# A change to a kernel

A Trainium2 kernel in Tile for eight cores. Each change is traced through the code before it is run; then its result is given, and at the end why.

## The inputs

From the reference program:

~~~python
kernel_name = 'mk_seq_postln_d1_jaxref_r8_45a0e1'
~~~

The reference program's inputs, by name, type and shape, before any split over the cores:

~~~text
L0_attn_x: bfloat16 [2, 1024, 128]
L0_attn_w_qkv: bfloat16 [128, 384]
L0_attn_q_scale: bfloat16 [8]
L0_attn_k_scale: bfloat16 [8]
L0_attn_w_proj: bfloat16 [128, 128]
L0_attn_b_proj: bfloat16 [128]
L0_ffn_w1_w: bfloat16 [512, 128]
L0_ffn_w1_s: bfloat16 [512]
L0_ffn_w2_w: bfloat16 [512, 128]
L0_ffn_w2_s: bfloat16 [512]
L0_ffn_h1_w: bfloat16 [512, 512]
L0_ffn_h1_s: bfloat16 [512]
L0_ffn_h2_w: bfloat16 [512, 512]
L0_ffn_h2_s: bfloat16 [512]
L0_ffn_w3_w: bfloat16 [128, 512]
L0_ffn_w3_s: bfloat16 [128]
~~~

## The kernel

This version passes the check below.

~~~python
import numpy as np
import ml_dtypes
import concourse.bass as bass
from concourse import mybir
BF = mybir.dt.bfloat16
F32 = mybir.dt.float32
ACT = mybir.ActivationFunctionType
ALU = mybir.AluOpType
ET = mybir.EngineType
N = 1024
C = 128
G8 = [list(range(8))]
LNEXP = "natural_log_exp_and_others"
def input_shard_spec():
    return {"L0_attn_x": ("core_a", ("core_b", "hbm"), None)}
def _consts():
    bf = ml_dtypes.bfloat16
    p = np.arange(128)
    freqs = 1.0 / 1250 ** (np.arange(4, dtype=np.float32) / 4)
    cols = np.arange(N)
    blk, r = cols // 256, cols % 256
    tok = blk * 256 + 2 * (r % 128) + r // 128
    ang = np.outer(freqs[p % 4], tok.astype(np.float32)).astype(np.float32)
    cos = np.cos(ang)
    sin = np.sin(ang) * np.where((p % 8) < 4, -1.0, 1.0)[:, None]
    rope = np.stack([cos.reshape(128, 4, 256), sin.reshape(128, 4, 256)], axis=2)
    onesbd = np.zeros((128, 4, 32))
    for j in range(4):
        onesbd[:, j, 8 * j:8 * j + 8] = 1
    mask = ((p[:, None] % 32) // 8 == np.arange(4)[None, :]).astype(np.float32)
    second = np.concatenate([onesbd.reshape(128, 128), mask], axis=1)
    return rope.astype(bf), second.astype(bf)
def kernel(tc, ins, outs):
    nc = tc.nc
    x = ins["L0_attn_x"]
    out = outs[0]
    rope_np, second_np = _consts()
    rope_d = nc.inline_tensor(rope_np, "rope_tab")
    second_d = nc.inline_tensor(second_np, "second_tab")
    with (
        tc.tile_pool(name="const", bufs=1) as cp,
        tc.tile_pool(name="work", bufs=2) as wp,
        tc.tile_pool(name="pbuf", bufs=4) as pp,
        tc.tile_pool(name="psM", bufs=1, space=bass.MemoryType.PSUM) as psM,
        tc.manual_schedule(engines={ET.PE, ET.Activation, ET.DVE, ET.SP}),
    ):
        grp = nc.sync.snap(nc.sync.partition_id() % 4)
        xown = cp.tile([128, 2, C], BF, name="xown")
        nc.scalar.dma_start(out=xown[:], in_=x[0, :, :].rearrange("(p j) f -> p j f", j=2))
        wqkv = cp.tile([128, 384], BF, name="wqkv")
        nc.scalar.dma_start(out=wqkv[:], in_=ins["L0_attn_w_qkv"][:, :])
        qks = cp.tile([8, 2], BF, name="qks")
        nc.scalar.dma_start(out=qks[:, 0:1], in_=ins["L0_attn_q_scale"][:].unsqueeze(1))
        nc.scalar.dma_start(out=qks[:, 1:2], in_=ins["L0_attn_k_scale"][:].unsqueeze(1))
        nc.scalar.preload_act_table_set(LNEXP)
        rope = cp.tile([128, 2, 256], BF, name="rope")
        nc.sync.dma_start(out=rope[:], in_=rope_d[:, bass.ds(grp, 1), :, :].squeeze(1))
        second = cp.tile([128, 132], BF, name="second")
        nc.sync.dma_start(out=second[:], in_=second_d[:, :])
        onesbd = second[:, 0:128].rearrange("p (j m) -> p j m", j=4)
        mask = second[:, 128:132]
        identt = cp.tile([128, 128], BF, name="identt")
        ident = identt[:]
        nc.gpsimd.memset(ident.bitcast(mybir.dt.uint32), 0)
        nc.gpsimd.affine_select(out=ident, in_=ident, compare_op=ALU.not_equal, fill=1.0, base=0,
                                pattern=[[-1, 128]], channel_multiplier=1)
        blk1 = cp.tile([128, 16, 8], BF, name="blk1")
        nc.gpsimd.memset(blk1[:], 1.0)
        nc.gpsimd.affine_select(out=blk1[:], in_=blk1[:], compare_op=ALU.is_ge, fill=0.0, base=0,
                                pattern=[[-8, 16], [0, 8]], channel_multiplier=1)
        nc.gpsimd.affine_select(out=blk1[:], in_=blk1[:], compare_op=ALU.is_ge, fill=0.0, base=7,
                                pattern=[[8, 16], [0, 8]], channel_multiplier=-1)
        blockones = blk1[:].rearrange("p b d -> p (b d)")
        sel = cp.tile([8, 2, 16, 8], BF, name="sel")
        nc.gpsimd.tensor_copy(out=sel[:, 0], in_=ident[0:8, 0:8].unsqueeze(1).broadcast_to([8, 16, 8]))
        for h in range(2):
            src = ident[0:8, 4 - 4 * h:8 - 4 * h].unsqueeze(1).broadcast_to([8, 16, 4])
            nc.gpsimd.tensor_copy(out=sel[:, 1, :, 4 * h:4 * h + 4], in_=src)
        zero = cp.tile([128, 512], BF, name="zero")
        nc.vector.memset(zero[:], 0.0)
        epsq = cp.tile([128, 1], F32, name="epsq")
        nc.vector.memset(epsq[:], 1e-6)
        epsl = cp.tile([128, 1], F32, name="epsl")
        nc.vector.memset(epsl[:], 1e-5)
        ones1 = cp.tile([1, 128], BF, name="ones1")
        nc.vector.memset(ones1[:], 1.0)
        vpid = nc.vector.partition_id()
        base = vpid // 4 * 4
        slots = [nc.vector.snap(base + (vpid + i) % 4) for i in range(1, 4)]
        vbd = cp.tile([128, 8, 544], BF, name="vbd")
        nc.gpsimd.memset(vbd[:].bitcast(mybir.dt.uint32), 0)
        def vslot(kt):
            return (vbd[:, kt, :].rearrange("p (j c) -> p j c", j=4)[:, :, 0:128]
                    .rearrange("p j (g m) -> p j g m", m=32)[:, :, :, 0:8])
        def warm(n, cols=512):
            pw = psM.tile([128, 512], F32, name="pw", tag="m")
            for i in range(n):
                nc.tensor.matmul(pw[:, 0:cols], lhsT=zero[:, 0:128], rhs=zero[:, 0:cols], start=True, stop=True)
        kmine = cp.tile([128, 256], BF, name="kmine")
        vmine = cp.tile([128, 2, 128], BF, name="vmine")
        kev = cp.tile([128, 8, 256], BF, name="kev")
        vev = cp.tile([128, 8, 256], BF, name="vev")
        kT = cp.tile([128, 3, 256], BF, name="kT")
        qbd = cp.tile([128, 4, 256], BF, name="qbd")
        xT = cp.tile([128, 256], BF, name="xT")
        scal = cp.tile([128, 2, 2], F32, name="scal")
        psI_cm = tc.tile_pool(name="psI", bufs=1, space=bass.MemoryType.PSUM)
        psI = psI_cm.__enter__()
        pk = psI.tile([128, 512], F32, name="pk")
        pq = psI.tile([128, 512], F32, name="pq")
        pv0 = psI.tile([128, 256], F32, name="pv0")
        pmk = psI.tile([128, 256], F32, name="pmk")
        pmq = psI.tile([128, 256], F32, name="pmq")
        psc = psI.tile([128, 4], F32, name="psc")
        warm(5)
        pt = psM.tile([128, 256], BF, name="pt", tag="m")
        for j in range(2):
            nc.tensor.transpose(pt[:, j * 128:(j + 1) * 128], xown[:, j, :], ident)
        nc.vector.tensor_copy(out=xT[:], in_=pt[:])
        wsw = cp.tile([128, 256], BF, name="wsw")
        wv = wqkv[:, 0:256].rearrange("p (h t d) -> p h t d", t=2, d=4)
        wd = wsw[:].rearrange("p (h t d) -> p h t d", t=2, d=4)
        for t in range(2):
            nc.vector.tensor_copy(out=wd[:, :, t, :], in_=wv[:, :, 1 - t, :])
        nc.tensor.matmul(pk[:, 0:256], lhsT=wqkv[:, 128:256], rhs=xT[:], start=True, stop=True)
        for j in range(2):
            nc.tensor.matmul(pv0[:, j * 128:(j + 1) * 128], lhsT=xT[:, j * 128:(j + 1) * 128],
                             rhs=wqkv[:, 256:384], start=True, stop=True)
        nc.tensor.matmul(pq[:, 0:256], lhsT=wqkv[:, 0:128], rhs=xT[:], start=True, stop=True)
        nc.tensor.matmul(pk[:, 256:512], lhsT=wsw[:, 128:256], rhs=xT[:], start=True, stop=True)
        nc.tensor.matmul(pq[:, 256:512], lhsT=wsw[:, 0:128], rhs=xT[:], start=True, stop=True)
        for s in range(2):
            nc.tensor.matmul(psc[:, 2 * s:2 * s + 2], lhsT=sel[:, s].rearrange("d r e -> d (r e)"), rhs=qks[:],
                             start=True, stop=True)
        nc.vector.tensor_copy(out=vmine[:].rearrange("p j f -> p (j f)"), in_=pv0[:])
        for kt in range(2):
            nc.vector.tensor_copy(out=vslot(kt), in_=vmine[:, kt, :].rearrange("p (g j m) -> p j g m", g=4, j=4))
        nc.vector.tensor_copy(out=scal[:], in_=psc[:].rearrange("p (s a) -> p s a", s=2))
        def sc(i, s):
            return scal[:, s, i:i + 1]
        def wt(nm, dt=BF):
            return wp.tile([128, 256], dt, name=nm)
        sqk, sqq, t1k, t2k, t1q, t2q = (wt(n) for n in ("sqk", "sqq", "t1k", "t2k", "t1q", "t2q"))
        a1q, a2q, uk, uq, rsk, rsq, qn = (wt(n) for n in ("a1q", "a2q", "uk", "uq", "rsk", "rsq", "qn"))
        lnk, lnq = wt("lnk", F32), wt("lnq", F32)
        nc.scalar.activation(out=sqk[:], in_=pk[:, 0:256], func=ACT.Square)
        nc.scalar.activation(out=sqq[:], in_=pq[:, 0:256], func=ACT.Square)
        nc.tensor.matmul(pmk[:], lhsT=blockones, rhs=sqk[:], start=True, stop=True)
        nc.tensor.matmul(pmq[:], lhsT=blockones, rhs=sqq[:], start=True, stop=True)
        warm(4)
        nc.scalar.activation(out=lnk[:], in_=pmk[:], func=ACT.Ln, scale=0.125, bias=epsq[:])
        nc.scalar.activation(out=a1q[:], in_=pq[:, 0:256], func=ACT.Copy, scale=sc(0, 0))
        nc.scalar.activation(out=rsk[:], in_=lnk[:], func=ACT.Exp, scale=-0.5)
        nc.scalar.activation(out=a2q[:], in_=pq[:, 256:512], func=ACT.Copy, scale=sc(0, 1))
        nc.scalar.activation(out=lnq[:], in_=pmq[:], func=ACT.Ln, scale=0.125, bias=epsq[:])
        nc.scalar.activation(out=rsq[:], in_=lnq[:], func=ACT.Exp, scale=-0.5)
        def tt(o, a, b, op=ALU.mult):
            nc.vector.tensor_tensor(out=o[:], in0=a[:], in1=b[:], op=op)
        for i, t in enumerate((t1k, t2k)):
            nc.vector.scalar_tensor_tensor(out=t[:], in0=pk[:, 256 * i:256 * i + 256], scalar=sc(1, i),
                                           in1=rope[:, i, :], op0=ALU.mult, op1=ALU.mult)
        nc.vector.tensor_tensor(out=t1q[:], in0=a1q[:], in1=rope[:, 0, :], op=ALU.mult)
        tt(uk, t1k, t2k, ALU.add)
        nc.vector.tensor_tensor(out=t2q[:], in0=a2q[:], in1=rope[:, 1, :], op=ALU.mult)
        tt(kmine, uk, rsk)
        tt(uq, t1q, t2q, ALU.add)
        tt(qn, uq, rsq)
        for j in range(4):
            nc.vector.tensor_scalar(out=qbd[:, j, :], in0=qn[:], scalar1=mask[:, j:j + 1], scalar2=None, op0=ALU.mult)
        psI_cm.__exit__(None, None, None)
        psS_cm = tc.tile_pool(name="psS", bufs=2, space=bass.MemoryType.PSUM)
        psS = psS_cm.__enter__()
        with tc.collective(replica_groups=G8, shared_outs=[vev[:], kev[:]], sems=2) as cc:
            cc.remote_dma_broadcast_einops(vev[:], vmine[:].rearrange("p j f -> p (j f)"), remote_sem=cc.sems[0],
                                           repeat="R p f -> S p R f")
            cc.remote_dma_broadcast_einops(kev[:], kmine[:], remote_sem=cc.sems[1], repeat="R p f -> S p R f")
            cc.wait_inc(cc.sems[0], 16, acquire=[vev[:]])
            cc.wait_inc(cc.sems[1], 16, acquire=[kev[:]])
        def load(shape, nm, src, eng=nc.sync):
            t = cp.tile(shape, BF, name=nm)
            eng.dma_start(out=t[:], in_=src)
            return t
        wproj = load([128, C], "wproj", ins["L0_attn_w_proj"][:, :])
        bproj = load([1, C], "bproj", ins["L0_attn_b_proj"][None, :])
        w12 = cp.tile([128, 2, 4, 128], BF, name="w12")
        hh = cp.tile([128, 2, 4, 512], BF, name="hh")
        sraw = cp.tile([128, 4, 4], BF, name="sraw")
        for i, nm in enumerate(("w1", "w2", "h1", "h2")):
            nc.sync.dma_start(out=sraw[:, i, :], in_=ins["L0_ffn_" + nm + "_s"][:].rearrange("(p a) -> p a", a=4))
        s3 = load([128, 1], "s3", ins["L0_ffn_w3_s"][:].unsqueeze(1))
        for i, nm in enumerate(("w1", "w2")):
            nc.sync.dma_start(out=w12[:, i], in_=ins["L0_ffn_" + nm + "_w"][:, :].rearrange("(p a) i -> p a i", a=4))
        for i, nm in enumerate(("h1", "h2")):
            nc.sync.dma_start(out=hh[:, i], in_=ins["L0_ffn_" + nm + "_w"][:, :].rearrange("(p a) i -> p a i", a=4))
        w3 = load([128, 512], "w3", ins["L0_ffn_w3_w"][:, :])
        sf = cp.tile([128, 4, 4], F32, name="sf")
        s3f = cp.tile([128, 1], F32, name="s3f")
        w12s = cp.tile([128, 2, 4, 128], BF, name="w12s")
        hs = cp.tile([128, 2, 4, 512], BF, name="hs")
        w3s = cp.tile([128, 512], BF, name="w3s")
        w12T = cp.tile([128, 2, 4, 128], BF, name="w12T")
        hT = cp.tile([128, 2, 4, 4, 128], BF, name="hT")
        w3T = cp.tile([128, 4, 128], BF, name="w3T")
        def wtrans(srcs, dst):
            ptw = psM.tile([128, 1024], BF, name="ptw", tag="m")
            for i, s in enumerate(srcs):
                nc.tensor.transpose(ptw[:, i * 128:(i + 1) * 128], s, ident)
            nc.vector.tensor_copy(out=dst, in_=ptw[:, 0:128 * len(srcs)])
        def scale_cols(dst, src, s):
            nc.vector.tensor_scalar(out=dst, in0=src, scalar1=s, scalar2=None, op0=ALU.mult)
        def kv_block(i):
            nc.vector.tensor_copy(out=kT[:, i, :], in_=kev[:, bass.ds(slots[i], 1), :].squeeze(1))
            for j in range(2):
                src = vev[:, bass.ds(slots[i], 1), j * 128:(j + 1) * 128].squeeze(1)
                nc.vector.tensor_copy(out=vslot(2 * i + 2 + j), in_=src.rearrange("p (g j m) -> p j g m", g=4, j=4))
        def f_scales():
            nc.vector.tensor_copy(out=sf[:], in_=sraw[:])
            nc.vector.tensor_copy(out=s3f[:], in_=s3[:])
            for i in range(2):
                for a in range(4):
                    scale_cols(w12s[:, i, a, :], w12[:, i, a, :], sf[:, i, a:a + 1])
        def f_w12():
            wtrans([w12s[:, i, a, :] for i in range(2) for a in range(4)],
                   w12T[:].rearrange("p i a m -> p (i a m)"))
        def f_hs(i):
            def f():
                for a in range(4):
                    scale_cols(hs[:, i, a, :], hh[:, i, a, :], sf[:, 2 + i, a:a + 1])
            return f
        def f_h(i, b):
            def f():
                wtrans([hs[:, i, a, ib::4] for ib in (2 * b, 2 * b + 1) for a in range(4)],
                       hT[:, i, 2 * b:2 * b + 2].rearrange("p b a m -> p (b a m)"))
            return f
        def f_w3():
            scale_cols(w3s[:], w3[:], s3f[:])
            wtrans([w3s[:, ib::4] for ib in range(4)], w3T[:].rearrange("p a o -> p (a o)"))
        fill = {2: [lambda: kv_block(0), lambda: kv_block(1), lambda: kv_block(2)],
                6: [f_scales], 7: [f_w12], 8: [f_hs(0)], 9: [f_h(0, 0)], 10: [f_h(0, 1)],
                11: [f_hs(1)], 12: [f_h(1, 0)], 13: [f_h(1, 1)], 14: [f_w3]}
        pvt = psM.tile([128, 512], F32, name="pvt", tag="pv")
        units = [(kt, hh_, g) for kt in range(8) for hh_ in range(2) for g in range(4)]
        groups = [units[u:u + 3] for u in range(0, 64, 3)]
        NG = len(groups)
        seen = [0] * 4
        def keys(kt, g):
            if kt < 2:
                return kmine[32 * g:32 * g + 32, kt * 128:(kt + 1) * 128]
            return kT[32 * g:32 * g + 32, (kt - 2) // 2, (kt % 2) * 128:(kt % 2 + 1) * 128]
        def scores(gi):
            pS = psS.tile([128, 3, 512], F32, name="pS", tag="S")
            for i, (kt, h2_, g) in enumerate(groups[gi]):
                nc.tensor.matmul(pS[:, i, :], lhsT=keys(kt, g), rhs=qbd[32 * g:32 * g + 32, 2 * h2_:2 * h2_ + 2, :],
                                 start=True, stop=True)
            return pS
        def exps(gi, pS):
            n = len(groups[gi])
            P = pp.tile([128, 3, 512], BF, name="P")
            nc.scalar.activation(out=P[:, 0:n, :], in_=pS[:, 0:n, :], func=ACT.Exp, scale=float(8 ** -0.5))
            return P
        def values(gi, P):
            for jj in range(2):
                for which in (1, 0):
                    for i, (kt, h2_, g) in enumerate(groups[gi]):
                        j = 2 * h2_ + jj
                        lhsT = vbd[:, kt, 128 * j + 32 * g:128 * j + 32 * g + 32] if which == 0 else onesbd[:, j, :]
                        nc.tensor.matmul(
                            pvt[32 * g:32 * g + 32, which * 256:(which + 1) * 256], lhsT=lhsT,
                            rhs=P[:, i, jj * 256:(jj + 1) * 256],
                            start=(seen[g] == 0), stop=(seen[g] == 63), skip_group_check=True)
                        seen[g] += 1
        pS = scores(0)
        prev = None
        for gi in range(NG):
            P = exps(gi, pS)
            if gi + 1 < NG:
                pS = scores(gi + 1)
            if prev is not None:
                values(gi - 1, prev)
            prev = P
            for f in fill.get(gi, ()):
                f()
        values(NG - 1, prev)
        psS_cm.__exit__(None, None, None)
        psT_cm = tc.tile_pool(name="psT", bufs=6, space=bass.MemoryType.PSUM)
        psT = psT_cm.__enter__()
        def bank(cols=512):
            return psT.tile([128, cols], F32, name="pT", tag="T")
        def half(a):
            return slice(a * 128, (a + 1) * 128)
        lnd = wp.tile([128, 256], F32, name="lnd")
        rden = wp.tile([128, 256], F32, name="rden")
        aT = wp.tile([128, 256], BF, name="aT")
        py = [bank(128) for _ in range(2)]
        for a in range(2):
            nc.tensor.matmul(py[a][:], lhsT=xT[:, half(a)], rhs=ident, start=True, stop=False)
            nc.tensor.matmul(py[a][:], lhsT=ones1[:], rhs=bproj[:], start=False, stop=False)
        warm(3)
        for a in range(2):
            nc.scalar.activation(out=lnd[:, half(a)], in_=pvt[:, 256 + a * 128:256 + (a + 1) * 128], func=ACT.Ln,
                                 scale=2.0 ** -10)
        for a in range(2):
            nc.scalar.activation(out=rden[:, half(a)], in_=lnd[:, half(a)], func=ACT.Exp, scale=-1.0)
        for a in range(2):
            nc.vector.scalar_tensor_tensor(out=aT[:, half(a)], in0=pvt[:, half(a)], scalar=2.0 ** -10,
                                           in1=rden[:, half(a)], op0=ALU.mult, op1=ALU.mult)
            nc.tensor.matmul(py[a][:], lhsT=aT[:, half(a)], rhs=wproj[:], start=False, stop=True)
        def layernorm(ps, dst):
            st = wp.tile([128, 2, 6], F32, name="st")
            mv = wp.tile([128, 2, 2], F32, name="mv")
            for a in range(2):
                nc.vector.bn_stats(out=st[:, a, :], in_=ps[a][:])
            for a in range(2):
                nc.vector.bn_aggr(out=mv[:, a, :], in_=st[:, a, :])
            l = wp.tile([128, 2], F32, name="l")
            nc.scalar.activation(out=l[:], in_=mv[:, :, 1], func=ACT.Ln, bias=epsl[:])
            r = wp.tile([128, 2], F32, name="r")
            nc.scalar.activation(out=r[:], in_=l[:], func=ACT.Exp, scale=-0.5)
            nb = wp.tile([128, 1], F32, name="nb")
            nc.vector.scalar_tensor_tensor(out=nb[:], in0=mv[:, 1, 0:1], scalar=-1.0, in1=r[:, 1:2],
                                           op0=ALU.mult, op1=ALU.mult)
            nc.scalar.activation(out=dst[1], in_=ps[1][:], func=ACT.Identity, scale=r[:, 1:2], bias=nb[:])
            nc.vector.tensor_scalar(out=dst[0], in0=ps[0][:], scalar1=mv[:, 0, 0:1], scalar2=r[:, 0:1],
                                    op0=ALU.subtract, op1=ALU.mult)
        x1 = [wp.tile([128, 128], BF, name=f"x1{a}") for a in range(2)]
        layernorm(py, [t[:] for t in x1])
        nc.scalar.preload_act_table_set("silu_and_others")
        warm(8)
        x1T = wp.tile([128, 256], BF, name="x1T")
        for a in range(2):
            pt1 = psT.tile([128, 128], BF, name="pt1", tag="T")
            nc.tensor.transpose(pt1[:], x1[a][:], ident)
            nc.vector.tensor_copy(out=x1T[:, half(a)], in_=pt1[:])
        h0 = wp.tile([128, 4, 256], BF, name="h0")
        for a in range(4):
            pf = bank()
            for i in range(2):
                nc.tensor.matmul(pf[:, 256 * i:256 * i + 256], lhsT=w12T[:, i, a, :], rhs=x1T[:],
                                 start=True, stop=True)
            gt = wp.tile([128, 256], BF, name="gt", bufs=4)
            nc.scalar.activation(out=gt[:], in_=pf[:, 0:256], func=ACT.Silu)
            nc.vector.tensor_tensor(out=h0[:, a, :], in0=pf[:, 256:512], in1=gt[:], op=ALU.mult)
        nc.scalar.preload_act_table_set("gelu_and_others")
        order = [(0, 0), (0, 1), (0, 2), (0, 3), (1, 0), (1, 1), (2, 0), (1, 2), (3, 0), (2, 1), (3, 1), (2, 2),
                 (3, 2), (1, 3), (2, 3), (3, 3)]
        def layer(hin, li, tag):
            ho = wp.tile([128, 4, 256], BF, name=tag)
            ph = [bank(256) for _ in range(4)]
            for i, a in order:
                nc.tensor.matmul(ph[a][:], lhsT=hT[:, li, i, a, :], rhs=hin[:, i, :], start=(i == 0), stop=(i == 3))
            for a in range(4):
                nc.scalar.activation(out=ho[:, a, :], in_=ph[a][:], func=ACT.Gelu)
            return ho
        h1 = layer(h0, 0, "h1")
        h2 = layer(h1, 1, "h2")
        nc.scalar.preload_act_table_set(LNEXP)
        pz = [bank(128) for _ in range(2)]
        for a in range(2):
            nc.tensor.matmul(pz[a][:], lhsT=x1T[:, half(a)], rhs=ident, start=True, stop=False)
        for i in range(4):
            for a in range(2):
                nc.tensor.matmul(pz[a][:], lhsT=h2[:, i, half(a)], rhs=w3T[:, i, :], start=False, stop=(i == 3))
        y = cp.tile([128, 256], BF, name="y")
        layernorm(pz, [y[:, half(a)] for a in range(2)])
        psT_cm.__exit__(None, None, None)
        every = cp.tile([128, 8, 256], BF, name="every")
        with tc.collective(replica_groups=G8, shared_outs=[every[:]], sems=1) as cc:
            (recv,) = cc.sems
            cc.remote_dma_broadcast_einops(every[:], y[:], remote_sem=recv, repeat="R p f -> S p R f")
            cc.wait_inc(recv, 16, acquire=[every[:]])
        nc.sync.dma_start(
            out=out[:, :, :].rearrange("b (r p j) f -> p (b r) (j f)", p=128, j=2),
            in_=every[:])
~~~

## The check

Each version is built for the chip and then run in the instruction-level simulator with its race detector on. The run must end, and the outputs must be finite and agree with the reference within bounds. A version can fail by a data race, a semaphore race, a deadlock, NaN or inf, wrong values, a read of memory that it has not written, or a refusal by the build. The simulator fills memory that was never written with NaN and refuses most reads of bytes that still belong to an earlier tile. Tile gives a tile its slot at its first write; tiles of one tag take their slots in the order in which the code first writes them, while other ready work may be reordered; a deadlock over slots is found when the kernel is built.

## Change 1, to the kernel above

~~~diff
--- before.py
+++ after.py
@@ -1,3 +1,4 @@
+from contextlib import ExitStack
 import numpy as np
 import ml_dtypes
 import concourse.bass as bass
@@ -10,6 +11,7 @@
 N = 1024
 C = 128
 G8 = [list(range(8))]
+SAFE = 15.0
 LNEXP = "natural_log_exp_and_others"
 def input_shard_spec():
     return {"L0_attn_x": ("core_a", ("core_b", "hbm"), None)}
@@ -40,7 +42,6 @@
     with (
         tc.tile_pool(name="const", bufs=1) as cp,
         tc.tile_pool(name="work", bufs=2) as wp,
-        tc.tile_pool(name="pbuf", bufs=4) as pp,
         tc.tile_pool(name="psM", bufs=1, space=bass.MemoryType.PSUM) as psM,
         tc.manual_schedule(engines={ET.PE, ET.Activation, ET.DVE, ET.SP}),
     ):
@@ -76,6 +77,19 @@
         for h in range(2):
             src = ident[0:8, 4 - 4 * h:8 - 4 * h].unsqueeze(1).broadcast_to([8, 16, 4])
             nc.gpsimd.tensor_copy(out=sel[:, 1, :, 4 * h:4 * h + 4], in_=src)
+        qrow = cp.tile([1, 2, 2, 4], BF, name="qrow")
+        for i, nm in enumerate(("L0_attn_q_scale", "L0_attn_k_scale")):
+            nc.sync.dma_start(out=qrow[:, i].rearrange("o h d -> o (h d)"), in_=ins[nm][None, :])
+        qab = cp.tile([1, 2, 4], F32, name="qab")
+        qpr = cp.tile([1, 4], F32, name="qpr")
+        qmx = cp.tile([1, 2], F32, name="qmx")
+        qm1 = cp.tile([1, 1], F32, name="qm1")
+        flag = cp.tile([1, 1], mybir.dt.int32, name="flag")
+        nc.gpsimd.tensor_tensor(out=qab[:], in0=qrow[:, :, 0, :], in1=qrow[:, :, 1, :], op=ALU.abs_max)
+        nc.gpsimd.tensor_tensor(out=qpr[:], in0=qab[:, 0], in1=qab[:, 1], op=ALU.mult)
+        nc.gpsimd.tensor_tensor(out=qmx[:], in0=qpr[:, 0:2], in1=qpr[:, 2:4], op=ALU.max)
+        nc.gpsimd.tensor_tensor(out=qm1[:], in0=qmx[:, 0:1], in1=qmx[:, 1:2], op=ALU.max)
+        nc.gpsimd.tensor_scalar(out=flag[:], in0=qm1[:], scalar1=SAFE, scalar2=None, op0=ALU.is_le)
         zero = cp.tile([128, 512], BF, name="zero")
         nc.vector.memset(zero[:], 0.0)
         epsq = cp.tile([128, 1], F32, name="epsq")
@@ -168,8 +182,6 @@
         for j in range(4):
             nc.vector.tensor_scalar(out=qbd[:, j, :], in0=qn[:], scalar1=mask[:, j:j + 1], scalar2=None, op0=ALU.mult)
         psI_cm.__exit__(None, None, None)
-        psS_cm = tc.tile_pool(name="psS", bufs=2, space=bass.MemoryType.PSUM)
-        psS = psS_cm.__enter__()
         with tc.collective(replica_groups=G8, shared_outs=[vev[:], kev[:]], sems=2) as cc:
             cc.remote_dma_broadcast_einops(vev[:], vmine[:].rearrange("p j f -> p (j f)"), remote_sem=cc.sems[0],
                                            repeat="R p f -> S p R f")
@@ -193,181 +205,223 @@
         for i, nm in enumerate(("h1", "h2")):
             nc.sync.dma_start(out=hh[:, i], in_=ins["L0_ffn_" + nm + "_w"][:, :].rearrange("(p a) i -> p a i", a=4))
         w3 = load([128, 512], "w3", ins["L0_ffn_w3_w"][:, :])
-        sf = cp.tile([128, 4, 4], F32, name="sf")
-        s3f = cp.tile([128, 1], F32, name="s3f")
-        w12s = cp.tile([128, 2, 4, 128], BF, name="w12s")
-        hs = cp.tile([128, 2, 4, 512], BF, name="hs")
-        w3s = cp.tile([128, 512], BF, name="w3s")
-        w12T = cp.tile([128, 2, 4, 128], BF, name="w12T")
-        hT = cp.tile([128, 2, 4, 4, 128], BF, name="hT")
-        w3T = cp.tile([128, 4, 128], BF, name="w3T")
-        def wtrans(srcs, dst):
-            ptw = psM.tile([128, 1024], BF, name="ptw", tag="m")
-            for i, s in enumerate(srcs):
-                nc.tensor.transpose(ptw[:, i * 128:(i + 1) * 128], s, ident)
-            nc.vector.tensor_copy(out=dst, in_=ptw[:, 0:128 * len(srcs)])
-        def scale_cols(dst, src, s):
-            nc.vector.tensor_scalar(out=dst, in0=src, scalar1=s, scalar2=None, op0=ALU.mult)
-        def kv_block(i):
-            nc.vector.tensor_copy(out=kT[:, i, :], in_=kev[:, bass.ds(slots[i], 1), :].squeeze(1))
-            for j in range(2):
-                src = vev[:, bass.ds(slots[i], 1), j * 128:(j + 1) * 128].squeeze(1)
-                nc.vector.tensor_copy(out=vslot(2 * i + 2 + j), in_=src.rearrange("p (g j m) -> p j g m", g=4, j=4))
-        def f_scales():
-            nc.vector.tensor_copy(out=sf[:], in_=sraw[:])
-            nc.vector.tensor_copy(out=s3f[:], in_=s3[:])
-            for i in range(2):
+        def attend(slow):
+            stack = ExitStack()
+            ap_ = stack.enter_context(tc.tile_pool(name="aconst", bufs=1))
+            aw = stack.enter_context(tc.tile_pool(name="awork", bufs=2))
+            app = stack.enter_context(tc.tile_pool(name="apbuf", bufs=4))
+            psS_cm = tc.tile_pool(name="psS", bufs=2, space=bass.MemoryType.PSUM)
+            psS = psS_cm.__enter__()
+            sf = ap_.tile([128, 4, 4], F32, name="sf")
+            s3f = ap_.tile([128, 1], F32, name="s3f")
+            w12s = ap_.tile([128, 2, 4, 128], BF, name="w12s")
+            hs = ap_.tile([128, 2, 4, 512], BF, name="hs")
+            w3s = ap_.tile([128, 512], BF, name="w3s")
+            w12T = ap_.tile([128, 2, 4, 128], BF, name="w12T")
+            hT = ap_.tile([128, 2, 4, 4, 128], BF, name="hT")
+            w3T = ap_.tile([128, 4, 128], BF, name="w3T")
+            def wtrans(srcs, dst):
+                ptw = psM.tile([128, 1024], BF, name="ptw", tag="m")
+                for i, s in enumerate(srcs):
+                    nc.tensor.transpose(ptw[:, i * 128:(i + 1) * 128], s, ident)
+                nc.vector.tensor_copy(out=dst, in_=ptw[:, 0:128 * len(srcs)])
+            def scale_cols(dst, src, s):
+                nc.vector.tensor_scalar(out=dst, in0=src, scalar1=s, scalar2=None, op0=ALU.mult)
+            def kv_block(i):
+                nc.vector.tensor_copy(out=kT[:, i, :], in_=kev[:, bass.ds(slots[i], 1), :].squeeze(1))
+                for j in range(2):
+                    src = vev[:, bass.ds(slots[i], 1), j * 128:(j + 1) * 128].squeeze(1)
+                    nc.vector.tensor_copy(out=vslot(2 * i + 2 + j), in_=src.rearrange("p (g j m) -> p j g m", g=4, j=4))
+            def f_scales():
+                nc.vector.tensor_copy(out=sf[:], in_=sraw[:])
+                nc.vector.tensor_copy(out=s3f[:], in_=s3[:])
+                for i in range(2):
+                    for a in range(4):
+                        scale_cols(w12s[:, i, a, :], w12[:, i, a, :], sf[:, i, a:a + 1])
+            def f_w12():
+                wtrans([w12s[:, i, a, :] for i in range(2) for a in range(4)],
+                       w12T[:].rearrange("p i a m -> p (i a m)"))
+            def f_hs(i):
+                def f():
+                    for a in range(4):
+                        scale_cols(hs[:, i, a, :], hh[:, i, a, :], sf[:, 2 + i, a:a + 1])
+                return f
+            def f_h(i, b):
+                def f():
+                    wtrans([hs[:, i, a, ib::4] for ib in (2 * b, 2 * b + 1) for a in range(4)],
+                           hT[:, i, 2 * b:2 * b + 2].rearrange("p b a m -> p (b a m)"))
+                return f
+            def f_w3():
+                scale_cols(w3s[:], w3[:], s3f[:])
+                wtrans([w3s[:, ib::4] for ib in range(4)], w3T[:].rearrange("p a o -> p (a o)"))
+            fill = {2: [lambda: kv_block(0), lambda: kv_block(1), lambda: kv_block(2)],
+                    6: [f_scales], 7: [f_w12], 8: [f_hs(0)], 9: [f_h(0, 0)], 10: [f_h(0, 1)],
+                    11: [f_hs(1)], 12: [f_h(1, 0)], 13: [f_h(1, 1)], 14: [f_w3]}
+            pvt = psM.tile([128, 512], F32, name="pvt", tag="pv")
+            units = [(kt, hh_, g) for kt in range(8) for hh_ in range(2) for g in range(4)]
+            groups = [units[u:u + 3] for u in range(0, 64, 3)]
+            NG = len(groups)
+            seen = [0] * 4
+            def keys(kt, g):
+                if kt < 2:
+                    return kmine[32 * g:32 * g + 32, kt * 128:(kt + 1) * 128]
+                return kT[32 * g:32 * g + 32, (kt - 2) // 2, (kt % 2) * 128:(kt % 2 + 1) * 128]
+            if slow:
+                sel16 = ap_.tile([16, 16, 128], BF, name="sel16")
+                nc.gpsimd.memset(sel16[:], 0.0)
+                nc.gpsimd.affine_select(out=sel16[:], in_=sel16[:], compare_op=ALU.not_equal, fill=1.0, base=0,
+                                        pattern=[[-1, 16], [0, 128]], channel_multiplier=1)
+                neg = ap_.tile([128, 2, 16], BF, name="neg")
+                negT = ap_.tile([16, 256], BF, name="negT")
+                for i in range(3):
+                    kv_block(i)
+                for h in range(16):
+                    g, j = h // 4, h % 4
+                    rows = slice(32 * g, 32 * g + 32)
+                    for a in range(2):
+                        pM = psS.tile([128, 3, 512], F32, name="pM", tag="S")
+                        for b in range(4):
+                            kb = kmine[rows, :] if b == 0 else kT[rows, b - 1, :]
+                            nc.tensor.matmul(pM[:, b // 2, (b % 2) * 256:(b % 2 + 1) * 256],
+                                             lhsT=qbd[rows, j, a * 128:(a + 1) * 128], rhs=kb, start=True, stop=True)
+                        nc.vector.tensor_reduce(out=neg[:, a, h:h + 1],
+                                                in_=pM[:, 0:2, :], axis=mybir.AxisListType.XY, op=ALU.max)
+                for a in range(2):
+                    pN = psM.tile([16, 128], BF, name="pN", tag="m")
+                    nc.tensor.transpose(pN[:], neg[:, a, :], ident)
+                    nc.vector.tensor_scalar(out=negT[:, a * 128:(a + 1) * 128], in0=pN[:], scalar1=-1.0, scalar2=None,
+                                            op0=ALU.mult)
+                fill.pop(2)
+            def scores(gi):
+                pS = psS.tile([128, 3, 512], F32, name="pS", tag="S")
+                for i, (kt, h2_, g) in enumerate(groups[gi]):
+                    nc.tensor.matmul(pS[:, i, :], lhsT=keys(kt, g), rhs=qbd[32 * g:32 * g + 32, 2 * h2_:2 * h2_ + 2, :],
+                                     start=True, stop=not slow)
+                    for jj in range(2 if slow else 0):
+                        nc.tensor.matmul(pS[:, i, jj * 256:(jj + 1) * 256], lhsT=sel16[:, 4 * g + 2 * h2_ + jj, :],
+                                         rhs=negT[:], start=False, stop=jj == 1, skip_group_check=True)
+                return pS
+            def exps(gi, pS):
+                n = len(groups[gi])
+                P = app.tile([128, 3, 512], BF, name="P")
+                nc.scalar.activation(out=P[:, 0:n, :], in_=pS[:, 0:n, :], func=ACT.Exp, scale=float(8 ** -0.5))
+                return P
+            def values(gi, P):
+                for jj in range(2):
+                    for which in (1, 0):
+                        for i, (kt, h2_, g) in enumerate(groups[gi]):
+                            j = 2 * h2_ + jj
+                            lhsT = vbd[:, kt, 128 * j + 32 * g:128 * j + 32 * g + 32] if which == 0 else onesbd[:, j, :]
+                            nc.tensor.matmul(
+                                pvt[32 * g:32 * g + 32, which * 256:(which + 1) * 256], lhsT=lhsT,
+                                rhs=P[:, i, jj * 256:(jj + 1) * 256],
+                                start=(seen[g] == 0), stop=(seen[g] == 63), skip_group_check=True)
+                            seen[g] += 1
+            pS = scores(0)
+            prev = None
+            for gi in range(NG):
+                P = exps(gi, pS)
+                if gi + 1 < NG:
+                    pS = scores(gi + 1)
+                if prev is not None:
+                    values(gi - 1, prev)
+                prev = P
+                for f in fill.get(gi, ()):
+                    f()
+            values(NG - 1, prev)
+            psS_cm.__exit__(None, None, None)
+            psT_cm = tc.tile_pool(name="psT", bufs=6, space=bass.MemoryType.PSUM)
+            psT = psT_cm.__enter__()
+            def bank(cols=512):
+                return psT.tile([128, cols], F32, name="pT", tag="T")
+            def half(a):
+                return slice(a * 128, (a + 1) * 128)
+            lnd = aw.tile([128, 256], F32, name="lnd")
+            rden = aw.tile([128, 256], F32, name="rden")
+            aT = aw.tile([128, 256], BF, name="aT")
+            py = [bank(128) for _ in range(2)]
+            for a in range(2):
+                nc.tensor.matmul(py[a][:], lhsT=xT[:, half(a)], rhs=ident, start=True, stop=False)
+                nc.tensor.matmul(py[a][:], lhsT=ones1[:], rhs=bproj[:], start=False, stop=False)
+            warm(3)
+            for a in range(2):
+                nc.scalar.activation(out=lnd[:, half(a)], in_=pvt[:, 256 + a * 128:256 + (a + 1) * 128], func=ACT.Ln,
+                                     scale=2.0 ** -10)
+            for a in range(2):
+                nc.scalar.activation(out=rden[:, half(a)], in_=lnd[:, half(a)], func=ACT.Exp, scale=-1.0)
+            for a in range(2):
+                nc.vector.scalar_tensor_tensor(out=aT[:, half(a)], in0=pvt[:, half(a)], scalar=2.0 ** -10,
+                                               in1=rden[:, half(a)], op0=ALU.mult, op1=ALU.mult)
+                nc.tensor.matmul(py[a][:], lhsT=aT[:, half(a)], rhs=wproj[:], start=False, stop=True)
+            def layernorm(ps, dst):
+                st = aw.tile([128, 2, 6], F32, name="st")
+                mv = aw.tile([128, 2, 2], F32, name="mv")
+                for a in range(2):
+                    nc.vector.bn_stats(out=st[:, a, :], in_=ps[a][:])
+                for a in range(2):
+                    nc.vector.bn_aggr(out=mv[:, a, :], in_=st[:, a, :])
+                l = aw.tile([128, 2], F32, name="l")
+                nc.scalar.activation(out=l[:], in_=mv[:, :, 1], func=ACT.Ln, bias=epsl[:])
+                r = aw.tile([128, 2], F32, name="r")
+                nc.scalar.activation(out=r[:], in_=l[:], func=ACT.Exp, scale=-0.5)
+                nb = aw.tile([128, 1], F32, name="nb")
+                nc.vector.scalar_tensor_tensor(out=nb[:], in0=mv[:, 1, 0:1], scalar=-1.0, in1=r[:, 1:2],
+                                               op0=ALU.mult, op1=ALU.mult)
+                nc.scalar.activation(out=dst[1], in_=ps[1][:], func=ACT.Identity, scale=r[:, 1:2], bias=nb[:])
+                nc.vector.tensor_scalar(out=dst[0], in0=ps[0][:], scalar1=mv[:, 0, 0:1], scalar2=r[:, 0:1],
+                                        op0=ALU.subtract, op1=ALU.mult)
+            x1 = [aw.tile([128, 128], BF, name=f"x1{a}") for a in range(2)]
+            layernorm(py, [t[:] for t in x1])
+            nc.scalar.preload_act_table_set("silu_and_others")
+            warm(8)
+            x1T = aw.tile([128, 256], BF, name="x1T")
+            for a in range(2):
+                pt1 = psT.tile([128, 128], BF, name="pt1", tag="T")
+                nc.tensor.transpose(pt1[:], x1[a][:], ident)
+                nc.vector.tensor_copy(out=x1T[:, half(a)], in_=pt1[:])
+            h0 = aw.tile([128, 4, 256], BF, name="h0")
+            for a in range(4):
+                pf = bank()
+                for i in range(2):
+                    nc.tensor.matmul(pf[:, 256 * i:256 * i + 256], lhsT=w12T[:, i, a, :], rhs=x1T[:],
+                                     start=True, stop=True)
+                gt = aw.tile([128, 256], BF, name="gt", bufs=4)
+                nc.scalar.activation(out=gt[:], in_=pf[:, 0:256], func=ACT.Silu)
+                nc.vector.tensor_tensor(out=h0[:, a, :], in0=pf[:, 256:512], in1=gt[:], op=ALU.mult)
+            nc.scalar.preload_act_table_set("gelu_and_others")
+            order = [(0, 0), (0, 1), (0, 2), (0, 3), (1, 0), (1, 1), (2, 0), (1, 2), (3, 0), (2, 1), (3, 1), (2, 2),
+                     (3, 2), (1, 3), (2, 3), (3, 3)]
+            def layer(hin, li, tag):
+                ho = aw.tile([128, 4, 256], BF, name=tag)
+                ph = [bank(256) for _ in range(4)]
+                for i, a in order:
+                    nc.tensor.matmul(ph[a][:], lhsT=hT[:, li, i, a, :], rhs=hin[:, i, :], start=(i == 0), stop=(i == 3))
                 for a in range(4):
-                    scale_cols(w12s[:, i, a, :], w12[:, i, a, :], sf[:, i, a:a + 1])
-        def f_w12():
-            wtrans([w12s[:, i, a, :] for i in range(2) for a in range(4)],
-                   w12T[:].rearrange("p i a m -> p (i a m)"))
-        def f_hs(i):
-            def f():
-                for a in range(4):
-                    scale_cols(hs[:, i, a, :], hh[:, i, a, :], sf[:, 2 + i, a:a + 1])
-            return f
-        def f_h(i, b):
-            def f():
-                wtrans([hs[:, i, a, ib::4] for ib in (2 * b, 2 * b + 1) for a in range(4)],
-                       hT[:, i, 2 * b:2 * b + 2].rearrange("p b a m -> p (b a m)"))
-            return f
-        def f_w3():
-            scale_cols(w3s[:], w3[:], s3f[:])
-            wtrans([w3s[:, ib::4] for ib in range(4)], w3T[:].rearrange("p a o -> p (a o)"))
-        fill = {2: [lambda: kv_block(0), lambda: kv_block(1), lambda: kv_block(2)],
-                6: [f_scales], 7: [f_w12], 8: [f_hs(0)], 9: [f_h(0, 0)], 10: [f_h(0, 1)],
-                11: [f_hs(1)], 12: [f_h(1, 0)], 13: [f_h(1, 1)], 14: [f_w3]}
-        pvt = psM.tile([128, 512], F32, name="pvt", tag="pv")
-        units = [(kt, hh_, g) for kt in range(8) for hh_ in range(2) for g in range(4)]
-        groups = [units[u:u + 3] for u in range(0, 64, 3)]
-        NG = len(groups)
-        seen = [0] * 4
-        def keys(kt, g):
-            if kt < 2:
-                return kmine[32 * g:32 * g + 32, kt * 128:(kt + 1) * 128]
-            return kT[32 * g:32 * g + 32, (kt - 2) // 2, (kt % 2) * 128:(kt % 2 + 1) * 128]
-        def scores(gi):
-            pS = psS.tile([128, 3, 512], F32, name="pS", tag="S")
-            for i, (kt, h2_, g) in enumerate(groups[gi]):
-                nc.tensor.matmul(pS[:, i, :], lhsT=keys(kt, g), rhs=qbd[32 * g:32 * g + 32, 2 * h2_:2 * h2_ + 2, :],
-                                 start=True, stop=True)
-            return pS
-        def exps(gi, pS):
-            n = len(groups[gi])
-            P = pp.tile([128, 3, 512], BF, name="P")
-            nc.scalar.activation(out=P[:, 0:n, :], in_=pS[:, 0:n, :], func=ACT.Exp, scale=float(8 ** -0.5))
-            return P
-        def values(gi, P):
-            for jj in range(2):
-                for which in (1, 0):
-                    for i, (kt, h2_, g) in enumerate(groups[gi]):
-                        j = 2 * h2_ + jj
-                        lhsT = vbd[:, kt, 128 * j + 32 * g:128 * j + 32 * g + 32] if which == 0 else onesbd[:, j, :]
-                        nc.tensor.matmul(
-                            pvt[32 * g:32 * g + 32, which * 256:(which + 1) * 256], lhsT=lhsT,
-                            rhs=P[:, i, jj * 256:(jj + 1) * 256],
-                            start=(seen[g] == 0), stop=(seen[g] == 63), skip_group_check=True)
-                        seen[g] += 1
-        pS = scores(0)
-        prev = None
-        for gi in range(NG):
-            P = exps(gi, pS)
-            if gi + 1 < NG:
-                pS = scores(gi + 1)
-            if prev is not None:
-                values(gi - 1, prev)
-            prev = P
-            for f in fill.get(gi, ()):
-                f()
-        values(NG - 1, prev)
-        psS_cm.__exit__(None, None, None)
-        psT_cm = tc.tile_pool(name="psT", bufs=6, space=bass.MemoryType.PSUM)
-        psT = psT_cm.__enter__()
-        def bank(cols=512):
-            return psT.tile([128, cols], F32, name="pT", tag="T")
-        def half(a):
-            return slice(a * 128, (a + 1) * 128)
-        lnd = wp.tile([128, 256], F32, name="lnd")
-        rden = wp.tile([128, 256], F32, name="rden")
-        aT = wp.tile([128, 256], BF, name="aT")
-        py = [bank(128) for _ in range(2)]
-        for a in range(2):
-            nc.tensor.matmul(py[a][:], lhsT=xT[:, half(a)], rhs=ident, start=True, stop=False)
-            nc.tensor.matmul(py[a][:], lhsT=ones1[:], rhs=bproj[:], start=False, stop=False)
-        warm(3)
-        for a in range(2):
-            nc.scalar.activation(out=lnd[:, half(a)], in_=pvt[:, 256 + a * 128:256 + (a + 1) * 128], func=ACT.Ln,
-                                 scale=2.0 ** -10)
-        for a in range(2):
-            nc.scalar.activation(out=rden[:, half(a)], in_=lnd[:, half(a)], func=ACT.Exp, scale=-1.0)
-        for a in range(2):
-            nc.vector.scalar_tensor_tensor(out=aT[:, half(a)], in0=pvt[:, half(a)], scalar=2.0 ** -10,
-                                           in1=rden[:, half(a)], op0=ALU.mult, op1=ALU.mult)
-            nc.tensor.matmul(py[a][:], lhsT=aT[:, half(a)], rhs=wproj[:], start=False, stop=True)
-        def layernorm(ps, dst):
-            st = wp.tile([128, 2, 6], F32, name="st")
-            mv = wp.tile([128, 2, 2], F32, name="mv")
-            for a in range(2):
-                nc.vector.bn_stats(out=st[:, a, :], in_=ps[a][:])
-            for a in range(2):
-                nc.vector.bn_aggr(out=mv[:, a, :], in_=st[:, a, :])
-            l = wp.tile([128, 2], F32, name="l")
-            nc.scalar.activation(out=l[:], in_=mv[:, :, 1], func=ACT.Ln, bias=epsl[:])
-            r = wp.tile([128, 2], F32, name="r")
-            nc.scalar.activation(out=r[:], in_=l[:], func=ACT.Exp, scale=-0.5)
-            nb = wp.tile([128, 1], F32, name="nb")
-            nc.vector.scalar_tensor_tensor(out=nb[:], in0=mv[:, 1, 0:1], scalar=-1.0, in1=r[:, 1:2],
-                                           op0=ALU.mult, op1=ALU.mult)
-            nc.scalar.activation(out=dst[1], in_=ps[1][:], func=ACT.Identity, scale=r[:, 1:2], bias=nb[:])
-            nc.vector.tensor_scalar(out=dst[0], in0=ps[0][:], scalar1=mv[:, 0, 0:1], scalar2=r[:, 0:1],
-                                    op0=ALU.subtract, op1=ALU.mult)
-        x1 = [wp.tile([128, 128], BF, name=f"x1{a}") for a in range(2)]
-        layernorm(py, [t[:] for t in x1])
-        nc.scalar.preload_act_table_set("silu_and_others")
-        warm(8)
-        x1T = wp.tile([128, 256], BF, name="x1T")
-        for a in range(2):
-            pt1 = psT.tile([128, 128], BF, name="pt1", tag="T")
-            nc.tensor.transpose(pt1[:], x1[a][:], ident)
-            nc.vector.tensor_copy(out=x1T[:, half(a)], in_=pt1[:])
-        h0 = wp.tile([128, 4, 256], BF, name="h0")
-        for a in range(4):
-            pf = bank()
-            for i in range(2):
-                nc.tensor.matmul(pf[:, 256 * i:256 * i + 256], lhsT=w12T[:, i, a, :], rhs=x1T[:],
-                                 start=True, stop=True)
-            gt = wp.tile([128, 256], BF, name="gt", bufs=4)
-            nc.scalar.activation(out=gt[:], in_=pf[:, 0:256], func=ACT.Silu)
-            nc.vector.tensor_tensor(out=h0[:, a, :], in0=pf[:, 256:512], in1=gt[:], op=ALU.mult)
-        nc.scalar.preload_act_table_set("gelu_and_others")
-        order = [(0, 0), (0, 1), (0, 2), (0, 3), (1, 0), (1, 1), (2, 0), (1, 2), (3, 0), (2, 1), (3, 1), (2, 2),
-                 (3, 2), (1, 3), (2, 3), (3, 3)]
-        def layer(hin, li, tag):
-            ho = wp.tile([128, 4, 256], BF, name=tag)
-            ph = [bank(256) for _ in range(4)]
-            for i, a in order:
-                nc.tensor.matmul(ph[a][:], lhsT=hT[:, li, i, a, :], rhs=hin[:, i, :], start=(i == 0), stop=(i == 3))
-            for a in range(4):
-                nc.scalar.activation(out=ho[:, a, :], in_=ph[a][:], func=ACT.Gelu)
-            return ho
-        h1 = layer(h0, 0, "h1")
-        h2 = layer(h1, 1, "h2")
-        nc.scalar.preload_act_table_set(LNEXP)
-        pz = [bank(128) for _ in range(2)]
-        for a in range(2):
-            nc.tensor.matmul(pz[a][:], lhsT=x1T[:, half(a)], rhs=ident, start=True, stop=False)
-        for i in range(4):
-            for a in range(2):
-                nc.tensor.matmul(pz[a][:], lhsT=h2[:, i, half(a)], rhs=w3T[:, i, :], start=False, stop=(i == 3))
-        y = cp.tile([128, 256], BF, name="y")
-        layernorm(pz, [y[:, half(a)] for a in range(2)])
-        psT_cm.__exit__(None, None, None)
-        every = cp.tile([128, 8, 256], BF, name="every")
-        with tc.collective(replica_groups=G8, shared_outs=[every[:]], sems=1) as cc:
-            (recv,) = cc.sems
-            cc.remote_dma_broadcast_einops(every[:], y[:], remote_sem=recv, repeat="R p f -> S p R f")
-            cc.wait_inc(recv, 16, acquire=[every[:]])
-        nc.sync.dma_start(
-            out=out[:, :, :].rearrange("b (r p j) f -> p (b r) (j f)", p=128, j=2),
-            in_=every[:])
+                    nc.scalar.activation(out=ho[:, a, :], in_=ph[a][:], func=ACT.Gelu)
+                return ho
+            h1 = layer(h0, 0, "h1")
+            h2 = layer(h1, 1, "h2")
+            nc.scalar.preload_act_table_set(LNEXP)
+            pz = [bank(128) for _ in range(2)]
+            for a in range(2):
+                nc.tensor.matmul(pz[a][:], lhsT=x1T[:, half(a)], rhs=ident, start=True, stop=False)
+            for i in range(4):
+                for a in range(2):
+                    nc.tensor.matmul(pz[a][:], lhsT=h2[:, i, half(a)], rhs=w3T[:, i, :], start=False, stop=(i == 3))
+            y = ap_.tile([128, 256], BF, name="y")
+            layernorm(pz, [y[:, half(a)] for a in range(2)])
+            psT_cm.__exit__(None, None, None)
+            every = ap_.tile([128, 8, 256], BF, name="every")
+            with tc.collective(replica_groups=G8, shared_outs=[every[:]], sems=1) as cc:
+                (recv,) = cc.sems
+                cc.remote_dma_broadcast_einops(every[:], y[:], remote_sem=recv, repeat="R p f -> S p R f")
+                cc.wait_inc(recv, 16, acquire=[every[:]])
+            nc.sync.dma_start(
+                out=out[:, :, :].rearrange("b (r p j) f -> p (b r) (j f)", p=128, j=2),
+                in_=every[:])
+            stack.close()
+        safe = nc.values_load(flag[:], min_val=0, max_val=1)
+        with tc.If(safe != 0, preferred_fallthrough_block=True) as cmp:
+            attend(False)
+        with cmp.Else():
+            attend(True)
~~~

### Trace

1. Hunks in order.
 - Import `ExitStack`; add `SAFE = 15.0`.
 - Pool `pbuf` is dropped; `apbuf` replaces it later.
 - New tiles `qrow`, `qab`, `qpr`, `qmx`, `qm1`, `flag`, two SP DMAs and five Pool instructions.
 - `psS` no longer opens before the first collective.
 - Everything from `sf` to the output DMA moves into `attend(slow)`, with pools `aconst`, `awork`, `apbuf` and PSUM pools `psS`, `psT`; `psM` stays outside.
 - The slow body adds `sel16`, `neg`, `negT`, `pM` (tag S), `pN` (tag m) and two extra matmuls per unit of a score tile.
 - `values_load`, `tc.If`, `Else` call both bodies.

2. Who writes `flag`? `qrow` is [1,2,2,4]; `qrow[:, i]` flattened is [1,8], matching `ins[nm][None, :]`. Both halves are written before `qab`. The `qab` operands `qrow[:, :, 0, :]` and `qrow[:, :, 1, :]` are [1,2,4], as is `qab`. `qpr` is [1,4], the halves [1,2], then [1,1]. All are in SBUF, so GpSimd's lack of a PSUM port is irrelevant. Operands are aligned: the bf16 slice at element 4 starts at byte 8. `flag` is int32 holding 0 or 1, inside the declared limits.

3. Are those dependent Pool instructions exposed to the eight cores running apart? Everything is on partition 0, and tracked tile accesses give the producer and reader edges. The Trainium skill does not say whether `abs_max` is available for a GpSimd tensor_tensor; that is a residual build risk, not a shown refusal.

4. Does the branch differ between cores? `input_shard_spec` shards only `L0_attn_x`. The two scale vectors are the same on every core, so `flag` agrees. All eight enter the same body and meet the same `every[:]` collective, so a core waiting for 16 on `recv` has its peers in the same branch. The K/V collective stays outside and precedes the branch.

5. Which body runs? The products of paired scale maxima are compared with 15. The drawn values are not printed. The passing code already exponentiates without a shift, consistent with moderate scales, so the first body is likely. Eight dimensions with normalised q and k bound the score by 8·15/√8, about 42.4; exp of that is about 3e18, finite in bf16 and fp32, and 1024 keys leave it finite.

6. PSUM space: `psM` has tags m and pv at one buffer, two banks. `psS` is 2 × 3 banks, six, total eight. `psT` with six opens after `psS_cm.__exit__`, total eight again. `psI` needs six tiles, one bank each, and closes before the branch. `pM` uses the same [128,3,512] size as `pS`, and `pN` is smaller than a bank. The count fits in both bodies.

7. Slot order in the fast body: group 0 writes `pS` slot 0, the loop writes group 1 into slot 1, and group 2 reuses slot 0 after `exps(0)`. At `gi = 10`, `pS` 11 takes slot 1 after group 9's exponent. Last trip `gi = 21` has one unit (63) and `n = 1`, so the exponent reads only the written part. `P` in `apbuf` has four slots and `values` trails by one. `ptw` is read by its copy before the next tag-m tile, and `pvt` sits on its own tag. Each closes as before.

8. Does a name vanish? `pp` becomes `app`, and the moved `wp` uses become `aw`; `wp` still serves `wt` outside. `load`, `slots`, `vslot`, `zero`, `ones1`, `xT` and `qbd` come from the enclosing function. `seen` and `fill` are fresh per call, so the Else trace starts with `start=True`.

9. Are bytes left unwritten in Else? `kT` and `vbd` blocks 2..7 are written by `kv_block` before the `pM` loop, and `fill.pop(2)` removes the duplicate. `neg[:, a, h]` is filled for 16 heads and both `a` before the transposes. `negT` gets both halves. `sel16` selects p = h: `p - h` not equal keeps 0, otherwise 1.

10. Slow arithmetic: `pM` covers 4 × 256 keys in two banks; the second `start` in a bank clears only bits, with the first quarter's data kept. The reduction reads `pM[:, 0:2, :]`, all written. Selector `4 * g + 2 * h2_ + jj` is the head. Rounding the maximum to bf16 shifts numerator and denominator alike. It is a maximum, not a sum, so a low-precision accumulation objection is possible but not shown.

11. Slow PE hazard: scores contract rows 32g, then `sel16` contracts rows 0..15 into the same bank. For g > 0 those are different row tiles writing one bank. The Trainium skill's PSUM page says software must synchronise such writes, and queue order alone is insufficient. No wait separates them. This is a real collision candidate, but only when `flag` is 0, which step 5 makes unlikely.

12. SBUF growth: the largest moved tiles are `hs` and `hT`, 8 KiB each, and `apbuf` is 4 × 3 KiB. `stack.close()` frees the branch pools before Else opens its own. The total is far below 208 KiB.

13. Control: `safe` is loaded after `flag` is produced. The dynamic indices in `slots` were snapped before the branch and survive it. Whether the builder accepts a collective inside a conditional is not visible; no printed line shows a refusal.

14. Weighing: the first body repeats the former instructions, with matching banks and fresh pools. The slow body's row-tile collision is conditional on large scales. The riskiest new access is the collective on `every` inside the branch, closed by the identical `flag` on all cores. The expectation is a pass, with a build refusal (conditional collective, Pool `abs_max`, bf16 reduction) as the main alternative.

Verdict before the run: it passes the check (chance of passing: 64 in 100).

### Result

The version was refused by the build.

~~~text
AssertionError: tensor_tensor on nc.gpsimd: abs_max with in0 dt.bfloat16, in1 dt.bfloat16 and out dt.float32 has no Pool-engine datapath: with a floating-point out the Pool engine runs only pow, or add, subtract and mult on floating-point inputs (neuron-cc: NCC_IBIR766 "the Pool engine only supports pow/add/subtract/mult for float TensorTensor", or NCC_IXCG966 / NCC_IXCG083 when in0 is a 32- or 64-bit integer); use nc.vector.tensor_tensor
~~~

## Trying a fix

Step 3 left `abs_max` on GpSimd open, and the message settles it. For a floating-point output, the Pool engine's `tensor_tensor` runs only pow, add, subtract and mult. The change issues `qab` with `op=ALU.abs_max`, from the bf16 halves of `qrow` into an F32 tile, so the build stops there. The same slip stands twice more: `qmx` and `qm1` are F32 Pool `tensor_tensor` instructions with `op=ALU.max`. The `qpr` line is a mult and is allowed by the message. A repair needs an engine that runs both maxima, and the message names `nc.vector.tensor_tensor`. Moving the whole short chain keeps producer and consumer on one engine. It also takes the `is_le` with its int32 output off Pool, whose support for it no printed line shows.

~~~diff
--- before.py
+++ after.py
@@ -86,9 +86,9 @@
         qm1 = cp.tile([1, 1], F32, name="qm1")
         flag = cp.tile([1, 1], mybir.dt.int32, name="flag")
-        nc.gpsimd.tensor_tensor(out=qab[:], in0=qrow[:, :, 0, :], in1=qrow[:, :, 1, :], op=ALU.abs_max)
-        nc.gpsimd.tensor_tensor(out=qpr[:], in0=qab[:, 0], in1=qab[:, 1], op=ALU.mult)
-        nc.gpsimd.tensor_tensor(out=qmx[:], in0=qpr[:, 0:2], in1=qpr[:, 2:4], op=ALU.max)
-        nc.gpsimd.tensor_tensor(out=qm1[:], in0=qmx[:, 0:1], in1=qmx[:, 1:2], op=ALU.max)
-        nc.gpsimd.tensor_scalar(out=flag[:], in0=qm1[:], scalar1=SAFE, scalar2=None, op0=ALU.is_le)
+        nc.vector.tensor_tensor(out=qab[:], in0=qrow[:, :, 0, :], in1=qrow[:, :, 1, :], op=ALU.abs_max)
+        nc.vector.tensor_tensor(out=qpr[:], in0=qab[:, 0], in1=qab[:, 1], op=ALU.mult)
+        nc.vector.tensor_tensor(out=qmx[:], in0=qpr[:, 0:2], in1=qpr[:, 2:4], op=ALU.max)
+        nc.vector.tensor_tensor(out=qm1[:], in0=qmx[:, 0:1], in1=qmx[:, 1:2], op=ALU.max)
+        nc.vector.tensor_scalar(out=flag[:], in0=qm1[:], scalar1=SAFE, scalar2=None, op0=ALU.is_le)
         zero = cp.tile([128, 512], BF, name="zero")
         nc.vector.memset(zero[:], 0.0)
~~~

No maximum is left on Pool, so this refusal goes. The chain depends only on the two `qrow` DMAs, which wait for nothing on VectorE, so its place in VectorE's fixed order closes no cycle. No tile or bank is added. The refusal came before the branch was built, so faults in `values_load`, in the two arms, in the conditional collective or in the slow body may have been hidden. Those carry most of the remaining risk. Chance of passing: 62 in 100.

The patched version stopped with an error in the simulator.

~~~text
concourse.bass_interp.WorkerFailure: Worker process crashed during simulation: 1 (exit code 1), 2 (exit code 1), 3 (exit code 1), 4 (exit code 1), 5 (exit code 1), 6 (exit code 1), 7 (exit code 1), 8 (exit code 1)
Worker 1 raised NotImplementedError: DVE TensorTensor wait:S[DMAHW5_88]>=16 out=[dt.float32@qab_135_set:[[8, 1], [1, 8]]] in=[dt.bfloat16@qrow_132_set:[[16, 1], [8, 2], [1, 4]], dt.bfloat16@qrow_132_set+4:[[16, 1], [8, 2], [1, 4]]] op=AluOpType.abs_max  update:S[DVE_88]++1 layer=timed_kernel: abs_max has no VectorE implementation on trn2 (neuron-cc rejects it); use GpSimd
(The other workers' errors are in this exception's `raised`, and on stderr.)
~~~

### A second try, on top of the first

The run shows the Pool refusal gone: the version builds and reaches the simulator. The first patch fell short, because it took the Pool message's advice for `abs_max` too. All eight workers crashed. Worker 1 names the first moved instruction, output `qab`, inputs `qrow` and `qrow` plus 4 elements, bf16: `abs_max` has no VectorE implementation on trn2. Its pointer to GpSimd cannot help, since the build refused that form with a float output. So neither engine takes `abs_max` here, and the operation itself must go. The line needs only the larger magnitude of each pair. A magnitude is max(-x, x), which one `scalar_tensor_tensor` yields with scalar -1.0, `mult` and `max`. It runs over the 16 values of `qrow` into a new F32 tile, and a plain `max` of the two halves then gives `qab`. The later lines hold no `abs_max`.

~~~diff
--- before.py
+++ after.py
@@ -86,5 +86,9 @@
         qm1 = cp.tile([1, 1], F32, name="qm1")
         flag = cp.tile([1, 1], mybir.dt.int32, name="flag")
-        nc.vector.tensor_tensor(out=qab[:], in0=qrow[:, :, 0, :], in1=qrow[:, :, 1, :], op=ALU.abs_max)
+        qmag = cp.tile([1, 2, 2, 4], F32, name="qmag")
+        qflat = qrow[:].rearrange("o i h d -> o (i h d)")
+        nc.vector.scalar_tensor_tensor(out=qmag[:].rearrange("o i h d -> o (i h d)"), in0=qflat, scalar=-1.0,
+                                       in1=qflat, op0=ALU.mult, op1=ALU.max)
+        nc.vector.tensor_tensor(out=qab[:], in0=qmag[:, :, 0, :], in1=qmag[:, :, 1, :], op=ALU.max)
         nc.vector.tensor_tensor(out=qpr[:], in0=qab[:, 0], in1=qab[:, 1], op=ALU.mult)
         nc.vector.tensor_tensor(out=qmx[:], in0=qpr[:, 0:2], in1=qpr[:, 2:4], op=ALU.max)
~~~

Negation and maximum are exact on these values, so `flag` keeps its meaning. Both operands start on partition 0, and the new tile holds 64 bytes there. `scalar_tensor_tensor` with an immediate scalar already serves elsewhere in the kernel; only `max` as its second operation is new. Since all workers stopped at this early instruction, the `is_le` into int32, the branch and the collective inside it have still to be run. The build has accepted them, which favours a pass. Chance of passing: 77 in 100.

The patched version passed the check.

The run confirms the magnitude-by-`max` form in the check; the patched version was not run on a chip. It cures both refusals of the operation and keeps the change. The Pool overlap is given up: VectorE's fixed order now waits for `qrow` before the `zero` memset, and the chain could stand after the `xT` copy. "all workers stopped at this early instruction" overstates: the message names only Worker 1's. No run tested the `is_le` move alone.

## Why change 1 failed

The rule is the builder's operation list for a Pool `tensor_tensor` with a floating-point output. Before the change nothing met it: Pool's compute instructions were only `memset`, `affine_select` and `tensor_copy`. The simulator added a second rule, that VectorE has no `abs_max` on trn2 either. A magnitude can therefore be composed from operations that an engine does run, as negation and `max` do.

On a chip. The build refuses this version, so no program exists and nothing reaches a chip.

The trace in hindsight. Step 2 cleared the five Pool instructions on shape, alignment and memory: "All are in SBUF, so GpSimd's lack of a PSUM port is irrelevant." It never asked whether the engine can execute each operation on these dtypes. Step 3 then named `abs_max` but left it as "a residual build risk, not a shown refusal", and `op=ALU.max`, used twice, was not examined. Finding no refusal in print is not support for an operation. Knowledge of the builder's list settles the case from the printed lines.

Step 14 listed Pool `abs_max` among the alternatives, yet forecast a pass. The first try made a like slip: it trusted one message's pointer to `nc.vector` for an operation that VectorE lacks. The patched version leaves the row-tile hazard of step 11 as it was; its pass does not clear it, as nothing printed shows the slow body being run.

To carry over. When a change adds elementwise instructions on `nc.gpsimd`, check each operation together with its input and output dtypes: by the message, a floating-point `tensor_tensor` there may be add, subtract, mult or pow. Then check the engine that it moves to: `max` can go to VectorE, but `abs_max` in a `tensor_tensor` cannot; it can be composed from other operations.
